# A change to a kernel

A Trainium2 kernel in raw Bass. Each change is traced through the code before it is run; then its result is given, and at the end why.

## The inputs

The reference program's inputs, by name, type and shape:

~~~text
x: float32 [1, 128, 256]
ctx_1024: float32 [1, 12544, 256]
mask_BxS2_bk1: bool [1, 12544]
mask_BxS2_ff1: float32 [1, 12544]
mask_BxSxS2_ik1: int32 [1, 128, 12544]
L0_xattn_w_kv: float32 [256, 2048]
L0_xattn_w_q: float32 [256, 1024]
L0_xattn_w_out1: float32 [1024, 256]
L0_xattn_w_out2: float32 [256, 256]
L0_xattn_gamma: float32 [256]
L0_attn_decay_logit: float32 []
L0_attn_out_scale: float32 []
L0_attn_q_scale: float32 [256]
L0_attn_k_scale: float32 [256]
L0_ffn_router_w: float32 [16, 256]
L0_ffn_router_bias: float32 [16]
L0_ffn_bank_mag: float32 [16, 256, 512]
L0_ffn_bank_freq: float32 [16, 256, 512]
L0_ffn_bank_phase: float32 [16, 512]
L0_ffn_bank_down: float32 [16, 512, 256]
L0_ffn_norm_w: float32 [256]
L1_xattn_Wq: float32 [256, 512]
L1_xattn_Wkv: float32 [256, 1024]
L1_xattn_Wo: float32 [512, 256]
L1_xattn_ln_x_g: float32 [256]
L1_xattn_ln_x_b: float32 [256]
L1_xattn_ln_l_g: float32 [256]
L1_xattn_ln_l_b: float32 [256]
L1_xattn_ln_o_g: float32 [256]
L1_xattn_ln_o_b: float32 [256]
L1_attn_ln_g: float32 [256]
L1_attn_ln_b: float32 [256]
L1_attn_mh_g: float32 [8, 64]
L1_attn_mh_b: float32 [8, 64]
L1_attn_W_up_l: float32 [512, 256]
L1_attn_b_up_l: float32 [512]
L1_attn_W_up_r: float32 [512, 256]
L1_attn_b_up_r: float32 [512]
L1_attn_W_down: float32 [256, 512]
L1_attn_b_down: float32 [256]
L1_attn_conv_w: float32 [4]
L1_attn_conv_b: float32 []
L1_attn_W_skip: float32 [512, 512]
L1_attn_b_skip: float32 [512]
L1_attn_W_i: float32 [8, 512]
L1_attn_b_i: float32 [8]
L1_attn_W_f: float32 [8, 512]
L1_attn_b_f: float32 [8]
L1_attn_W_o: float32 [512, 512]
L1_attn_b_o: float32 [512]
L1_attn_W_q: float32 [512, 512]
L1_attn_b_q: float32 [512]
L1_attn_W_k: float32 [512, 512]
L1_attn_b_k: float32 [512]
L1_attn_W_v: float32 [512, 512]
L1_attn_b_v: float32 [512]
L1_ffn_wr: float32 [256]
L1_ffn_br: float32 []
L1_ffn_W1: float32 [8, 256, 1024]
L1_ffn_b1: float32 [8, 1024]
L1_ffn_W2: float32 [8, 1024, 256]
L1_ffn_b2: float32 [8, 256]
L2_xattn_wq: float32 [256, 256]
L2_xattn_wk: float32 [256, 256]
L2_xattn_wv: float32 [256, 256]
L2_xattn_ln_gamma: float32 [256]
L2_xattn_ln_beta: float32 [256]
L2_xattn_dense_w: float32 [256, 256]
L2_xattn_dense_b: float32 [256]
L2_attn_W_qkv: float32 [256, 768]
L2_attn_W_o: float32 [256, 256]
L2_ffn_gate_w: float32 [8, 256]
L2_ffn_fc1_w: float32 [8, 1024, 256]
L2_ffn_fc1_b: float32 [8, 1, 1024]
L2_ffn_fc2_w: float32 [8, 1024, 256]
L2_ffn_fc2_b: float32 [8, 1, 256]
L3_attn_Wq: float32 [256, 256]
L3_attn_bq: float32 [256]
L3_attn_Wk: float32 [256, 256]
L3_attn_bk: float32 [256]
L3_attn_Wv: float32 [256, 256]
L3_attn_bv: float32 [256]
L3_attn_Wo: float32 [256, 256]
L3_attn_bo: float32 [256]
L3_ffn_g_info: float32 [12, 2, 256]
L3_ffn_W_qkv: float32 [256, 768]
L3_ffn_W_proj: float32 [256, 256]
L3_ffn_b_proj: float32 [256]
~~~

## The kernel

This version passes the check below. Parts that the changes do not touch are left out, as marked.

~~~python
from contextlib import ExitStack
import concourse.bass as bass
from concourse import mybir
ALU = mybir.AluOpType
ACT = mybir.ActivationFunctionType
# ... lines 6 to 11 stand in the diff
DC = D // 128
S2 = 12544
CH = 896
CT = CH // 128
HALF = CH // 2
# ... lines 17 to 23 stand in the diff
BUFFER = 4096
HELD = 3 * S2
class Stage:
    resting = []
    def __init__(self, nc, name, fast=0, held=0):
        self.fast, self.arena_size = fast, ARENA - fast - held
        self.nc, self.name, self.ctx, self.sems = nc, name, ExitStack(), {}
    def __enter__(self):
        self.ctx.__enter__()
        self.arena = self.ctx.enter_context(self.nc.sbuf_tensor(f"{self.name}_sbuf", [128, self.arena_size], F32))
        if self.fast:
            self.fast_arena = self.ctx.enter_context(self.nc.sbuf_tensor(f"{self.name}_fast", [128, self.fast], F32R))
# ... lines 36 to 40 left out
        for sem in Stage.resting:
# ... lines 42 to 46 left out
    def sb(self, name, shape, dt=F32):
        n = 1
        for d in shape[1:]:
            n *= d
        if dt == F32R:
            assert self.used_fast + n <= self.fast, f"{self.name}: no room for {name}"
            v = self.fast_arena[0:shape[0], self.used_fast:self.used_fast + n]
            self.used_fast += n
        else:
            assert self.used + n <= self.arena_size, f"{self.name}: no room for {name}"
            v = self.arena[0:shape[0], self.used:self.used + n]
            self.used += n
            if dt != F32:
                v = v.bitcast(dt)
        names = "abcd"[:len(shape) - 1]
        if len(names) > 1:
            v = v.rearrange(f"p ({' '.join(names)}) -> p {' '.join(names)}", **dict(zip(names, shape[1:])))
        return v
    def ps(self, name, banks=1):
        at = self.banks
# ... lines 67 to 69 left out
    def sem(self, name):
        if name not in self.sems:
            self.sems[name] = self.nc.alloc_semaphore(f"{self.name}_{name}")
        return self.sems[name]
# ... lines 74 to 85 left out
def linker(eng, sem, base=0):
    count = [0]
    def link(ins):
        count[0] += 1
        ins.then_inc(sem, 1)
        eng.wait_ge(sem, base + count[0])
    link.count = count
# ... lines 93 to 118 left out
        self.s, self.x, self.ident, self.ps = s, x, ident, ps
# ... lines 120 to 139 left out
def finish(eng, ins, sem, n=1):
    ins.then_inc(sem, 1)
    eng.wait_ge(sem, n)
def pe_transposes(pe, ps, src, ident, n=DC):
    for c in range(n):
        mm = pe.transpose(ps[:, c * 128:(c + 1) * 128], src[:, c * 128:(c + 1) * 128], ident[:, :])
# ... lines 146 to 148 left out
        mm = pe.matmul(out, lhsT(c), rhs(c), start=(c == 0), stop=(c == n - 1))
    return mm
def first_parts(A):
    raw, mean, rstd = A["soon"][:, 0:2 * CH], A["soon"][:, 2 * CH:3 * CH], A["soon"][:, 3 * CH:4 * CH]
    weights = A["soon"][:, 4 * CH:SOON].rearrange("p (w c e) -> p w c e", w=3, c=DC)
    return raw.rearrange("p (c k) -> p c k", c=DC), mean, rstd, [weights[:, i, :, :] for i in range(3)]
class FirstParts:
    def __init__(self, s, A):
        self.A = A
        s.hand_on(A, "raw_in", "mean_in", "rstd_in", "wq_in", "wk_in", "wv_in")
    def sp(self, sp):
        A = self.A
        raw, mean, rstd, weights = first_parts(A)
        sp.dma_start(raw, A["ctxT"][:, :, 0:CH]).then_inc(A["sems"]["raw_in"], 16)
        for name, dst in (("mean", mean), ("rstd", rstd)):
            sp.dma_start(dst, A["ctx_" + name][0:CH].partition_broadcast(128)).then_inc(A["sems"][name + "_in"], 16)
        for name, dst in zip(("wq", "wk", "wv"), weights):
            sp.dma_start(dst, A["L1_xattn_" + name]).then_inc(A["sems"][name + "_in"], 16)
class ProjectedAttention:
    HD = 64
    RING = 8
    def __init__(self, s, H, A, prefix, ident, scale, keysT_dram, mask_dram=None, tail=None, parts_dram=None, side=None,
                 norm_dram=None, decay=None):
        self.s, self.H, self.A, self.prefix, self.ident, self.scale = s, H, A, prefix, ident, scale
        self.keysT_dram, self.mask_dram, self.tail, self.parts_dram = keysT_dram, mask_dram, tail, parts_dram
        self.side, self.norm_dram, self.decay = side, norm_dram, decay
        self.P, self.E = H // 2, H * self.HD
        self.N = NCH + (1 if tail is not None else 0)
        self.M = self.P * self.N
        E, P = self.E, self.P
        self.raw = s.sb("raw", [128, DC, CH]) if norm_dram is None else first_parts(A)[0]
# ... lines 180 to 191 left out
        flat = [self.pT[:, :, :, :, :].rearrange("p a b c d -> p (a b c d)"), pair]
        self.flat = flat[0].rearrange("p (n k) -> p n k", k=T)
# ... lines 194 to 203 left out
        self.outT, self.acc = s.sb("outT", [128, T]), s.sb("acc", [128, H, self.HD])
        self.l, self.far = s.sb("l", [128, H]), s.sb("far", [128, 1])
        self.negm = s.sb("negm", [128, 2, H])
# ... lines 207 to 209 left out
            self.bias = s.sb("bias", [128, 2, CH])
        else:
            self.bias = s.sb("bias", [128, 1, CH])
# ... lines 213 to 216 left out
        self.ps_o = s.ps("o")[:, 0:T]
# ... lines 218 to 233 left out
        uses = [("k", 0, i) for i in range(len(self.halves(0)))]
# ... lines 235 to 241 left out
        self.slot = {use: i % 3 for i, use in enumerate(uses)}
        self.before = {use: uses[i - 3] for i, use in enumerate(uses) if i >= 3}
    @staticmethod
    def tiles(n):
        return CT if n < NCH else 1
    def halves(self, n):
# ... lines 248 to 258 left out
    def wait(self, eng, name, count):
        if count > 0:
            eng.wait_ge(self.s.sem(name), count)
# ... lines 262 to 298 left out
            eng.wait_ge(s.sem("bias"), ahead)
# ... lines 300 to 304 left out
    def sp_scatter(self, sp, m):
        s, j = self.s, m % 2
        sp.wait_ge(s.sem("blocks"), 2 * m + 2)
        self.wait(sp, f"pT_in{j}", m // 2 * 16)
# ... lines 309 to 324 left out
            sp.wait_ge(s.sem("bias"), n)
# ... lines 326 to 330 left out
        sp.dma_start(self.raw_mask[:, :], self.mask_dram[n * CH:(n + 1) * CH].partition_broadcast(128)).then_inc(self.s.sem("mask_in"), 16)
# ... lines 332 to 348 left out
    def pe_queries(self, pe, nxT, nxT_sem, count=1):
# ... lines 350 to 357 left out
    def pe_slot(self, pe, *use):
        if use in self.before:
            kind, i, half = self.before[use]
# ... lines 361 to 371 left out
    def pe_keys(self, pe, m, i):
# ... lines 373 to 379 left out
        lo, width = self.halves(n)[i]
# ... lines 381 to 412 left out
        for i, (lo, width) in enumerate(self.halves(n)):
# ... lines 414 to 427 left out
    def pe_values(self, pe, m):
# ... lines 429 to 436 left out
        for t in range(self.tiles(n)):
            for c in range(4):
                at = pr % 4 * T + 32 * c
# ... lines 440 to 446 left out
        pe.transpose(self.ps_o, self.outT[:, :], self.ident[:, :]).then_inc(s.sem("turn"), 1)
# ... lines 448 to 481 left out
    def act_keys(self, act, m, i):
        s = self.s
        lo, width = self.halves(m // self.P)[i]
# ... lines 485 to 524 left out
        (high, _), raw = {"wk": (self.wk, self.wk_raw), "wv": (self.wv, self.wv_raw),
                          "side": (self.side.w, self.side_raw) if self.side is not None else (None, None)}[name]
# ... lines 527 to 589 left out
    def dve_keys(self, dve, m, i):
        s = self.s
        lo, width = self.halves(m // self.P)[i]
# ... lines 593 to 607 left out
            dve.wait_ge(s.sem("bias"), n + 1)
        bias = self.bias[:, n % 2 if self.mask_dram is not None else 0, 0:parts * width]
# ... lines 610 to 638 left out
        dve.wait_ge(s.sem("turn"), m + 1)
# ... lines 640 to 645 left out
                                     op0=ALU.mult, op1=ALU.add).then_inc(s.sem("acc"), 1)
# ... lines 647 to 674 left out
        dve.wait_ge(s.sem("acc"), 2 * self.M)
# ... lines 676 to 714 left out
            pool.wait_ge(s.sem("mask_in"), (n + 1) * 16)
            pool.tensor_scalar(self.bias[:, n % 2, :], self.raw_mask[:, :], 1.0, -FAR, ALU.subtract, ALU.mult).then_inc(s.sem("bias"), 1)
        else:
            pool.memset(self.bias[:, n % 2, 0:T], 0.0).then_inc(s.sem("bias"), 1)
# ... lines 719 to 753 left out
    def pe_outputs(self, pe, ps):
        s, P = self.s, self.P
        flat = self.flat
# ... lines 757 to 768 left out
    def dve_outputs(self, dve):
        s, P = self.s, self.P
        flat = self.flat
# ... lines 772 to 774 left out
class ContextSide:
# ... lines 776 to 778 left out
        self.s, self.A = s, A
# ... lines 780 to 791 left out
    def wait(self, eng, name, count):
        if count > 0:
            eng.wait_ge(self.s.sem(name), count)
# ... lines 795 to 803 left out
        s, A = self.s, self.A
# ... lines 805 to 850 left out
        for _ in range(3):
# ... lines 852 to 888 left out
    def dve_end(self, dve, link):
        s, kv = self.s, self.A["kv_sum"]
        dve.wait_ge(s.sem("summed"), NCH)
        for c, v, one, square in ((0, 2, 0, 1), (1, 0, 128, 129)):
            cut, total = slice(c * 128, (c + 1) * 128), self.total[:, c, :]
# ... lines 894 to 897 left out
    def pool_start(self, pool):
        s = self.s
        pool.wait_ge(s.sem("side_mask_in"), 16)
        mask = self.beta[:, 0:NCH * CT]
# ... lines 902 to 954 left out
        self.s, self.A = s, A
# ... lines 956 to 1014 left out
                       pattern=[[-1, 128]], channel_multiplier=1).then_inc(s.sem("ident"), 1)
    pool.wait_ge(s.sem("ident"), 1)
# ... lines 1017 to 1036 left out
def stage_l0_xattn(nc, A, x, ident):
    H = 16
# ... lines 1039 to 1064 left out
            pe.wait_ge(s.sem("ident"), 1)
# ... lines 1066 to 1108 left out
def stage_l1_xattn(nc, A, x, ident):
    H = 8
# ... lines 1111 to 1172 left out
def stage_l2_xattn(nc, A, x, ident):
    with Stage(nc, "l2x", held=HELD + SMALL) as s:
        keys = LastKeys(s, A)
        raw = keys.raw(8)
        first = FirstExperts(s, A, "L2_ffn_", expert_buffers(A["ahead"]))
        wq, wd, g, b, bd, _, _ = small_weights(A)
# ... lines 1179 to 1221 left out
        def _(dve):
# ... lines 1223 to 1227 left out
            dve.tensor_tensor(kvd[:, :, 128:136], hm[:, :].unsqueeze(1).to_broadcast([128, DC, 8]),
                              kv[:, :, 128:129].to_broadcast([128, DC, 8]), ALU.mult).then_inc(s.sem("kvd"), 1)
# ... lines 1230 to 1242 left out
            for c in range(DC):
                dve.tensor_tensor(att[:, c * 128:(c + 1) * 128].rearrange("p (h e) -> p h e", h=8),
                                         num[:, c, 0:128].rearrange("p (h e) -> p h e", h=8),
                                         den[:, c, :].unsqueeze(2).to_broadcast([128, 8, 16]), ALU.mult).then_inc(s.sem("att"), 1)
# ... lines 1247 to 1254 left out
def small_weights(A):
    sizes, places, at = (DC * D, DC * D, D, D, D, 3 * DC * D, DC * D), [], 0
# ... lines 1257 to 1263 left out
        self.A = A
        s.hand_on(A, "wq_in", "wd_in", "g_in", "b_in", "bd_in", "w_qkv_in", "w_out_in")
    def sp(self, sp):
        A = self.A
# ... lines 1268 to 1274 left out
class LastKeys:
    def __init__(self, s, A):
        self.s, self.A = s, A
        self.early = range(8)
        self.late = range(8, NCH)
    def raw(self, n=4):
        return self.s.sb("raw_mask", [128, n, CH], I32)
    def load_mask(self, sp, raw, chunks):
        s = self.s
        for i, n in enumerate(chunks):
            if i >= raw.shape[1]:
                sp.wait_ge(s.sem("bias"), i - raw.shape[1] + 1)
            sp.dma_start(raw[:, i % raw.shape[1], :], self.A["mask_ik1"][:, n * CH:(n + 1) * CH]).then_inc(
                s.sem(f"raw_in{i % raw.shape[1]}"), 16)
    def act_mask(self, act, raw, chunks):
        s = self.s
        for i, n in enumerate(chunks):
            act.wait_ge(s.sem(f"raw_in{i % raw.shape[1]}"), i // raw.shape[1] * 16 + 16)
            act.activation(self.A["key_bias"][:, n * CH:(n + 1) * CH], raw[:, i % raw.shape[1], :], ACT.Copy, scale=NEG, bias=-NEG).then_inc(
                s.sem("bias"), 1)
def stage_l3_xattn(nc, A, x, ident):
    H, P, SEG, NS = 16, 8, 14, 7
    R = 8
    SEGS = [(0, 0, 2), (0, 2, 6), (0, 6, NCH)] + [(g, 0, NCH) for g in range(1, P)]
    size = [(c1 - c0) * CT // 2 for _, c0, c1 in SEGS]
    first = [sum(size[:i]) for i in range(len(SEGS) + 1)]
    units = [(i, n, a) for i, (_, c0, c1) in enumerate(SEGS) for n in range(c0, c1) for a in range(2)]
    unit0 = [sum(2 * (c1 - c0) for _, c0, c1 in SEGS[:i]) for i in range(len(SEGS) + 1)]
    accs = [2 if i == 0 or SEGS[i][1] == 0 else 3 for i in range(len(SEGS))]
    placed = {}
    for i in range(1, len(SEGS)):
        todo = range(unit0[i], unit0[i + 1])
        rate = min(1.5, (size[i - 1] - 1.5) / len(todo))
        for j, k in enumerate(todo):
            placed.setdefault(first[i - 1] + int(j * rate), []).append(k)
    phases = []
    for i, n in enumerate(size):
# ... lines 1312 to 1322 stand in the diff
        xn = flat("xn", D)
# ... lines 1324 to 1330 stand in the diff
        kept, diff, alpha = s.sb("kept", [128, 3, 2]), s.sb("diff", [128, 2, 2]), s.sb("alpha", [128, 2, 2])
        outT, acc = s.sb("outT", [128, T]), s.sb("acc", [128, H, 32])
        att = xn[:, :].rearrange("p (h e) -> p h e", e=16)
        ps_s = [s.ps(f"s{i}", 2) for i in range(2)]
        ps_t = [s.ps(f"t{i}") for i in range(3)]
        ps_o = s.ps("o")
        block = s.block()
        def wait(eng, name, count):
            if count > 0:
                eng.wait_ge(s.sem(name), count)
        uses, due, last = [("queries", 0)], None, None
        for i, groups, ends in phases:
# ... lines 1343 to 1348 stand in the diff
        uses.append(("turn", len(SEGS) - 1))
        slot = {use: i % 3 for i, use in enumerate(uses)}
        before = {use: uses[i - 3] for i, use in enumerate(uses) if i >= 3}
# ... lines 1352 to 1359 stand in the diff
                j, lo = g % 2, seg * SEG * T
                if g < 2:
                    sp.wait_ge(s.sem(f"k_ones{g}"), seg + 1)
                for part, b in (("ctx_high", 0), ("ctx_low", 1), ("ctx_high", 2)):
                    sp.dma_start(kst[j][b:128:4, lo:lo + SEG * T].bitcast(F32),
                                 A[part][32 * g:32 * g + 32, lo:lo + SEG * T]).then_inc(s.sem(f"k_in{j}{seg}"), 16)
            def values(q):
                g, seg = divmod(q, NS)
# ... lines 1368 to 1376 stand in the diff
                keys(1, seg)
            for q in range(P * NS):
                if q + 2 < P * NS:
                    values(q + 2)
# ... lines 1381 to 1386 stand in the diff
            for g in range(P):
                mm = pe.transpose(ps_s[g // 4][:, 0, (g % 4) * T:(g % 4 + 1) * T],
                                  wide[:, g, :, :, :].rearrange("p a r b -> p (a r b)"), ident[:, :])
# ... lines 1390 to 1392 left out
            pe.wait_ge(s.sem("eye"), 2)
            def loaded(g, seg):
                pe.wait_ge(s.sem(f"k_in{g % 2}{seg}"), (g // 2 + 1) * 48)
            def scores(k):
# ... lines 1397 to 1399 left out
                wait(pe, f"max{a}", k // 2)
                for h in range(2):
                    lo = n * CH + h * HALF
                    mm = pe.matmul(ps_s[a][:, h, 0:HALF], qs[:, g, a, :], kst[g % 2][:, lo:lo + HALF], start=True, stop=True)
                mm.then_inc(s.sem(f"scores{a}"), 1)
            def queries(i):
                b = slot["queries", i]
                wait_slot(pe, ("queries", i))
                pe.wait_ge(s.sem("m"), i + 1)
                pe.transpose(ps_t[b][:, 0:T], wide[:, SEGS[i][0], :, :, :].rearrange("p a r b -> p (a r b)"),
                             ident[:, :]).then_inc(s.sem("qb_ps"), 1)
            def tiles(i, u):
                g, b = SEGS[i][0], slot["tiles", u]
                wait_slot(pe, ("tiles", u))
# ... lines 1414 to 1435 stand in the diff
                pe.wait_ge(s.sem("outT"), i + 1)
                pe.transpose(ps_t[b][:, 0:T], outT[:, :], ident[:, :]).then_inc(s.sem("out_ps"), 1)
            for k in range(unit0[1]):
                scores(k)
            queries(0)
            due, last = None, None
            for i, groups, ends in phases:
                for u in groups:
                    tiles(i, u)
                    for k in placed.get(u, []):
# ... lines 1446 to 1451 stand in the diff
                    for u in last[1]:
                        values(last[0], u)
                due, last = last[0] if last is not None and last[2] else None, (i, groups, ends)
            for u in last[1]:
                values(last[0], u)
            turn(last[0])
        @block.scalar
        def _(act):
# ... lines 1460 to 1466 left out
            for i in range(2):
                act.activation(eye[:, i, :], ident[:, :], ACT.Copy).then_inc(s.sem("eye"), 1)
# ... lines 1469 to 1474 left out
            for seg in range(2, NS):
                ones(0, seg)
            for i, groups, ends in phases:
# ... lines 1478 to 1484 stand in the diff
                if accs[i] == 3 and groups[0] == first[i]:
                    act.wait_ge(s.sem("diff"), i)
                    act.activation(alpha[:, i - 1, :], diff[:, i - 1, :], ACT.Exp).then_inc(s.sem("alpha"), 1)
        @block.gpsimd
        def _(pool):
            pool.memset(wide[:, :, :, :, :], 0.0).then_inc(s.sem("cleared"), 1)
            pool.memset(qs[:, :, :, :].bitcast(F32), 0.0).then_inc(s.sem("cleared"), 1)
            pool.memset(qb[:, :, :, :].bitcast(F32), 0.0).then_inc(s.sem("cleared"), 1)
# ... lines 1493 to 1495 left out
            def largest(i):
# ... lines 1497 to 1500 left out
                wait(pool, "qb_ps", i if accs[i] == 3 else 0)
                link(pool.tensor_copy(w[0].bitcast(F32R), negm[:, 0, :]))
                link(pool.tensor_tensor(rest[:, 0, :], negm[:, 0, :], w[0], ALU.subtract))
                link(pool.tensor_copy(w[1].bitcast(F32R), rest[:, 0, :]))
# ... lines 1505 to 1510 stand in the diff
                pool.wait_ge(s.sem(f"v_in{q % 2}"), (q // 2 + 1) * 16)
                wait(pool, "values", (q - 1) * 7)
                pool.tensor_copy(v[:, q % 2, :, :, 0:16], v_in[:, q % 2, :, :, :]).then_inc(s.sem("v"), 1)
            pool.wait_ge(s.sem("v_ones"), 2)
# ... lines 1515 to 1526 stand in the diff
            link(dve.memset(far[:, :], -FAR))
            dve_moments(dve, link, x[:, :], st[:, :], mv, 1e-5, s.sem("x_var"))
            dve_rescale(dve, link, xn[:, :], x[:, :], mv, s.sem("x_var"), s.sem("x_std"), s.sem("xn"))
# ... lines 1530 to 1537 left out
            def largest(k):
                i, n, a = units[k]
                start = n == SEGS[i][1]
                if start:
                    wait(dve, "m", i)
# ... lines 1543 to 1549 stand in the diff
                dve.wait_ge(s.sem("qb_ps"), i + 1)
                dve.wait_ge(s.sem("cleared"), 3)
# ... lines 1552 to 1557 stand in the diff
                mine = acc[:, 2 * g:2 * g + 2, :]
                parts = ps_t[b][:, 0:T].rearrange("p (h a e) -> p h a e", h=2, a=2)
                if accs[i] == 3:
                    dve.wait_ge(s.sem("alpha"), i)
                    dve.wait_ge(s.sem("acc"), done)
                    for a in range(2):
                        dve.scalar_tensor_tensor(out=acc[:, 2 * g + a, :], in0=acc[:, 2 * g + a, :], scalar=alpha[:, i - 1, a:a + 1],
                                                 in1=parts[:, 0, a, :], op0=ALU.mult, op1=ALU.add).then_inc(s.sem("acc"), 1)
                else:
                    dve.tensor_copy(mine, parts[:, 0, :, :]).then_inc(s.sem("acc"), 1)
                dve.wait_ge(s.sem("acc"), done + accs[i] - 1)
                dve.tensor_tensor(mine, mine, parts[:, 1, :, :], ALU.add).then_inc(s.sem("acc"), 1)
            def out(i):
                dve.wait_ge(s.sem("values"), first[i + 1])
                wait(dve, "out_ps", i)
                dve.tensor_copy(outT[:, :], ps_o[:, 0:T]).then_inc(s.sem("outT"), 1)
            for k in range(unit0[1]):
                largest(k)
            queries(0)
            due, last = None, None
            for i, groups, ends in phases:
# ... lines 1579 to 1586 stand in the diff
                    out(last)
                due, last = last, i if ends else None
            out(last)
            turn(last)
            dve.wait_ge(s.sem("acc"), sum(accs))
            link = linker(dve, s.sem("dve_end"))
            link(dve.reciprocal(att[:, :, :], acc[:, :, 16:32]))
            link(dve.tensor_tensor(att[:, :, :], att[:, :, :], acc[:, :, 0:16], ALU.mult))
            link(dve.tensor_tensor(x[:, :], x[:, :], att[:, :, :].rearrange("p h e -> p (h e)"), ALU.add))
def add_cols(a, n):
    return a.unsqueeze(2).to_broadcast([a.shape[0], a.shape[1], n])
# ... lines 1598 to 1635 left out
class SmallHeads:
    H, HD = 16, 16
    def __init__(self, s, A, x, ident, w_dram, bias=None, q_scale=1.0, w=None):
        self.s, self.A, self.ident, self.w_dram, self.bias_dram, self.q_scale = s, A, ident, w_dram, bias, q_scale
        self.w = s.sb("w_qkv", [128, DC, 3 * D]) if w is None else w
        self.bias = s.sb("b_qkv", [128, 3 * D]) if bias else None
# ... lines 1642 to 1665 left out
        for lo, hi, ps in ((0, 512, self.ps_a[:, :]), (512, 768, self.ps_b[:, 0:D])):
# ... lines 1667 to 1695 left out
class PairedValues:
# ... lines 1697 to 1699 left out
    def slot(self, w):
# ... lines 1701 to 1703 left out
    def act(self, act, v):
        s = self.s
        act.wait_ge(s.sem("v_clear"), 1)
        for w in range(2):
            act.activation(self.slot(w), v.rearrange("p (i w e) -> p i w e", w=2, e=16)[:, :, w, :], ACT.Copy).then_inc(s.sem("v_pairs"), 1)
# ... lines 1709 to 1728 left out
class OutProjection:
    def __init__(self, s, A, x, ident, w_dram, ps_t, ps_o, bias=None, w=None):
        self.s, self.A, self.x, self.ident, self.w_dram, self.bias_dram = s, A, x, ident, w_dram, bias
        self.ps_t, self.ps_o = ps_t, ps_o
        self.w, self.yT = s.sb("w_out", [128, DC, D]) if w is None else w, s.sb("yT", [128, DC, T])
        self.y = s.sb("y", [128, D])
        self.bias = s.sb("b_out", [128, D]) if bias else None
# ... lines 1736 to 1739 left out
    def pe_turned(self, pe, yT):
# ... lines 1741 to 1743 left out
        pe_dense(pe, self.ps_o[:, 0:D], lambda c: yT[:, c, :], lambda c: self.w[:, c, :]).then_inc(s.sem("out_ps"), 1)
# ... lines 1745 to 1748 left out
    def pe(self, pe):
        s = self.s
        pe.wait_ge(s.sem("y_ready"), 1)
        pe_transposes(pe, self.ps_t, self.y, self.ident).then_inc(s.sem("yT_ps"), 1)
        pe.wait_ge(s.sem("w_out_in"), 16)
        pe.wait_ge(s.sem("yT"), 1)
        pe_dense(pe, self.ps_o[:, 0:D], lambda c: self.yT[:, c, :], lambda c: self.w[:, c, :]).then_inc(s.sem("out_ps"), 1)
    def dve(self, dve, link):
        s, x = self.s, self.x
        dve.wait_ge(s.sem("yT_ps"), 1)
        dve.tensor_copy(self.yT[:, :, :], cols(self.ps_t)).then_inc(s.sem("yT"), 1)
# ... lines 1760 to 1764 left out
def stage_l2_attn(nc, A, x, ident):
    with Stage(nc, "l2a", held=HELD + SMALL) as s:
        keys = LastKeys(s, A)
        raw = keys.raw(3)
        buffers = expert_buffers(A["ahead"])
        first = FirstExperts(s, A, "L2_ffn_", buffers + l2_buffers(A), len(buffers))
# ... lines 1771 to 1803 left out
        def _(dve):
# ... lines 1805 to 1819 left out
            for g in range(4):
                dve.wait_ge(s.sem("scores"), g + 1)
                dve.tensor_tensor(st[:, g, :, :], cols(hd.ps_h[g], 4),
                                  A["causal"][:, :].unsqueeze(1).to_broadcast([128, 4, T]), ALU.mult).then_inc(s.sem("st"), 1)
# ... lines 1824 to 1829 left out
    def dve(self, dve, link, src, bias=None):
# ... lines 1831 to 1850 left out
class SmallValues:
# ... lines 1852 to 1854 left out
    def pe(self, pe, ready, count):
        s, hd = self.s, self.hd
        for g in range(4):
            pe.wait_ge(ready, count(g))
# ... lines 1859 to 1908 left out
def stage_l3_ffn(nc, A, x, ident):
    REG = 5
    R = 16 * REG
    with Stage(nc, "l3f") as s:
# ... lines 1913 to 1923 left out
        negm, l = s.sb("negm", [128, 16]), s.sb("l", [128, 16])
# ... lines 1925 to 2103 left out
    for at in range(0, region.shape[1] // BUFFER * BUFFER, BUFFER):
# ... lines 2105 to 2110 left out
    def __init__(self, s, A, prefix, buffers, first=0):
        self.A, self.prefix, self.buffers, self.first = A, prefix, buffers, first
        s.hand_on(A, *[f"{w}_in{e}" for e in range(first, len(buffers)) for w in ("w1", "w2")])
    def sp(self, sp):
        A = self.A
# ... lines 2116 to 2119 left out
class SlottedExperts:
# ... lines 2121 to 2123 left out
        self.s, self.A, self.x, self.ident, self.prefix = s, A, x, ident, prefix
        self.first, self.spill = first, spill
# ... lines 2126 to 2140 left out
        self.ps_x, self.ps_h, self.ps_t = ([s.ps(f"ps_{n}{i}") for i in range(2)] for n in "xht")
# ... lines 2142 to 2153 left out
        s, A, p = self.s, self.A, self.prefix
# ... lines 2155 to 2214 left out
    def pe_turned(self, pe, g):
        s, R = self.s, self.rows(g)
# ... lines 2217 to 2238 left out
    def pe_back(self, pe):
        s = self.s
        pe.wait_ge(s.sem("gated"), 1)
        for g in range(self.G):
            R = self.rows(g)
            mm = pe.transpose(self.ps_k[0:R, g * T:(g + 1) * T], self.gated[:, g * T:g * T + R], self.ident[:, :])
        mm.then_inc(s.sem("back_ps"), 1)
    def pe_out(self, pe):
        s = self.s
        pe.wait_ge(s.sem("back"), self.G)
        for g in range(self.G):
            R = self.rows(g)
# ... lines 2251 to 2257 left out
    def act_group(self, act, g):
        s, R = self.s, self.rows(g)
# ... lines 2260 to 2265 left out
    def act_back(self, act):
        s = self.s
        act.wait_ge(s.sem("back_ps"), 1)
        for g in range(self.G):
            R = self.rows(g)
# ... lines 2271 to 2275 left out
    def dve_hidden(self, dve, g):
        s, R = self.s, self.rows(g)
# ... lines 2278 to 2282 left out
    def dve_down(self, dve, g):
        s, R = self.s, self.rows(g)
# ... lines 2285 to 2295 left out
def stage_l1_ffn(nc, A, x, ident):
    E, SPILL = 8, 3
    with Stage(nc, "l1f", held=HELD + SMALL) as s:
# ... lines 2299 to 2307 left out
        fl32, z, slot = s.sb("fl32", [128, 1]), s.sb("z", [128, 1]), s.sb("slot", [128, 2])
        extra = s.sb("extra", [128, 4, 2 * E])
        over, past, tb = s.sb("over", [128, E]), s.sb("past", [128, SPILL, E]), s.sb("tb", [128, 1])
        count = s.sb("count", [128, SPILL])
# ... lines 2312 to 2407 left out
def stage_l2_ffn(nc, A, x, ident):
    E = 8
    with Stage(nc, "l2f", held=HELD) as s:
# ... lines 2411 to 2419 left out
        ok, at, base, slot = s.sb("ok", [128, 2, E]), s.sb("at", [128, 2, E]), s.sb("base", [128, E]), s.sb("slot", [128, 2])
# ... lines 2421 to 2495 left out
def stage_l0_ffn(nc, A, x, ident):
# ... lines 2497 to 2503 left out
    with Stage(nc, "l0f", held=SOON) as s:
# ... lines 2505 to 2512 left out
        sp_, pos, mag = s.sb("sp", [128, 2, 2, F]), s.sb("pos", [128, 2, 2, F]), s.sb("mag", [128, 3, 2, F])
# ... lines 2514 to 2517 left out
        acc, sq = s.sb("acc", [128, D]), s.sb("sq", [128, D])
        ps_m, ps_f = [s.ps(f"ps_m{j}") for j in range(2)], [s.ps(f"ps_f{j}") for j in range(2)]
        ps_t, ps_y = s.ps("ps_t"), [s.ps(f"ps_y{j}") for j in range(2)]
# ... lines 2521 to 2577 left out
                        pe.wait_ge(s.sem("acc"), (n - 1) * 2 + j + 1)
# ... lines 2579 to 2623 left out
        def _(dve):
# ... lines 2625 to 2630 left out
            def turned(n):
# ... lines 2632 to 2635 left out
                for j in range(2):
                    for f in range(FC):
                        at = slice(f * T, (f + 1) * T)
# ... lines 2639 to 2666 left out
                        dve.wait_ge(s.sem("acc"), e)
                    dve.scalar_tensor_tensor(out=acc[:, :], in0=ps_y[j][:, 0:D], scalar=gate[:, e:e + 1],
                                             in1=acc[:, :], op0=ALU.mult, op1=ALU.add).then_inc(s.sem("acc"), 1)
# ... lines 2670 to 2707 left out
            dve.wait_ge(s.sem("acc"), E)
# ... lines 2709 to 2718 left out
def stage_l1_attn(nc, A, x, ident):
    H, HD, I = 8, 64, 512
# ... lines 2721 to 2724 left out
    with Stage(nc, "mls", held=AHEAD + BUFFER) as s:
        first = FirstExperts(s, A, "L1_ffn_", expert_buffers(A["ahead"]) + expert_buffers(A["experts0"]))
# ... lines 2727 to 2746 left out
        halves, far = s.sb("halves", [128, 2]), s.sb("far", [128, T])
# ... lines 2748 to 2752 left out
        P = [s.ps(f"P{n}") for n in range(8)]
# ... lines 2754 to 2778 left out
        def _(pool):
# ... lines 2780 to 2783 left out
            pool.affine_select(out=halves[:, 0:1], in_=A["ones"][:, 0:1], compare_op=ALU.is_ge, fill=0.0, base=HD - 1,
                               pattern=[[0, 1]], channel_multiplier=-1).then_inc(s.sem("halves"), 1)
            pool.affine_select(out=halves[:, 1:2], in_=A["ones"][:, 0:1], compare_op=ALU.is_ge, fill=0.0, base=-HD,
                               pattern=[[0, 1]], channel_multiplier=1).then_inc(s.sem("halves"), 1)
        @block.tensor
        def _(pe):
# ... lines 2790 to 2831 left out
            for c in range(IC):
                for odd in range(2):
                    lo = HD * odd
# ... lines 2835 to 2838 left out
            pe.wait_ge(s.sem("halves"), 2)
# ... lines 2840 to 3008 left out
def more_layouts(i, out):
# ... lines 3010 to 3015 left out
    for n in "gb":
        out[f"L1_xattn_x_{n}_cols"] = i["L1_xattn_ln_x_" + n].reshape(DC, 128).T
    out["L1_xattn_ln_l_cols"] = np.stack([i["L1_xattn_ln_l_" + n].reshape(DC, 128).T for n in "gb"], 1)
    for n in ("ln_o_g", "ln_o_b"):
        out["L1_xattn_" + n] = i["L1_xattn_" + n]
# ... lines 3021 to 3026 stand in the diff
    for n in ("ln_gamma", "ln_beta", "dense_b"):
        out["L2_xattn_" + n] = i["L2_xattn_" + n]
    out["L0_attn_decay_logit"] = i["L0_attn_decay_logit"].reshape(1)
    out["L0_attn_out_scale"] = i["L0_attn_out_scale"].reshape(1)
    out["L0_attn_q_scale"] = i["L0_attn_q_scale"].reshape(DC, 128).T
    out["L0_attn_k_scale"] = i["L0_attn_k_scale"].reshape(DC, 128).T
# ... lines 3033 to 3078 left out
def program(nc, A, stages):
    Stage.resting = []
    with ExitStack() as ctx:
        x = ctx.enter_context(nc.sbuf_tensor("x", [T, D], F32))
        ident = ctx.enter_context(nc.sbuf_tensor("ident", [128, 128], F32))
# ... lines 3084 to 3097 left out
        for stage in [*stages, stage_store]:
            if stage is stage_l0_ffn:
                A["soon"], A["sems"] = soon.enter_context(nc.sbuf_tensor("soon", [128, SOON], F32)), {}
            if stage is stage_l1_attn:
                soon.close()
                ahead_at = -(-nc.sbuf_base // 32) * 32
                A["ahead"], A["sems"] = held.enter_context(nc.sbuf_tensor("ahead", [128, AHEAD], F32)), {}
                experts_at = -(-nc.sbuf_base // 32) * 32
                A["experts0"] = held.enter_context(nc.sbuf_tensor("experts0", [128, BUFFER], F32))
            if stage is stage_l1_ffn:
# ... lines 3108 to 3114 stand in the diff
                A["kst"] = [nc.alloc_sbuf_tensor_at("last_keys0", [128, S2], F32R, offset=experts_at)]
                A["kst"].append(nc.alloc_sbuf_tensor_at("last_keys1", [128, S2], F32R, offset=ahead_at))
            stage(nc, A, x, ident)
# ... lines 3118 to 3120 left out
def chunked(a, p=128):
    import numpy as np
    a = np.asarray(a)
    return np.ascontiguousarray(a.reshape(-1, p, a.shape[-1]).transpose(1, 0, 2))
# ... lines 3125 to 3144 left out
    arrays, A = {}, {}
    for name, a in layouts(inputs).items():
        arrays[f"in_{name}"] = a
        A[name] = nc.dram_tensor(f"in_{name}", a.shape, mybir.dt.from_np(a.dtype), kind="ExternalInput").ap()
# ... lines 3149 to 3152 left out
~~~

## The check

Each version is built for the chip and then run in the instruction-level simulator with its race detector on. The run must end, and the outputs must be finite and agree with the reference within bounds. A version can fail by a data race, a semaphore race, a deadlock, NaN or inf, wrong values, a read of memory that it has not written, or a refusal by the build. The simulator fills memory that was never written with NaN and refuses most reads of bytes that still belong to an earlier tile.

## Change 1, to the kernel above

~~~diff
--- before.py
+++ after.py
@@ -6,6 +6,7 @@
 AX = mybir.AxisListType
 F32 = mybir.dt.float32
 I32 = mybir.dt.int32
+BF16 = mybir.dt.bfloat16
 F32R = mybir.dt.float32r
 T = 128
 D = 256
@@ -17,7 +18,7 @@
 NCH = S2 // CH
 ARENA = 52080
 FAR = -2.0 ** 100
-NEG = 954.0 * 2 ** 20
+NEG = 952.0 * 2 ** 20
 AHEAD = S2
 SOON = 4 * CH + 3 * DC * 512
 SMALL = 2 * DC * D + 3 * D + 4 * DC * D
@@ -1312,11 +1313,21 @@
         parts = max(1, round(n / 4))
         for j in range(parts):
             phases.append((i, range(first[i] + j * n // parts, first[i] + (j + 1) * n // parts), j == parts - 1))
-    fast = P * 2 * T + 2 * 2 * T + 2 * T
+    fast = P * 2 * T + 2 * 2 * T
+    HEAD = 49
+    halves = [(n * CH + lo, k) for n in range(NCH) for lo, k in ((0, 4), (4 * T, 3))]
+    inner = [u for i, n in enumerate(size) for u in range(first[i], first[i + 1] - 3) if u >= HEAD]
+    cut_pool = {u: j + 1 for j, u in enumerate(u for u in inner if (u - HEAD) % 7 in (0, 4))}
+    cut_dve = {u: j + 1 for j, u in enumerate(u for u in inner if (u - HEAD) % 7 == 2)}
+    cut = {**cut_pool, **cut_dve}
+    open_step = {first[2] + 2 * j: j for j in range(len(halves))}
     with Stage(nc, "l3x", fast=fast, held=HELD) as s:
-        kst, bias = A["kst"], A["key_bias"]
+        kst, bias, opened = A["kst"], A["key_bias"], A["open_keys"]
         qs, qb = s.sb("qs", [128, P, 2, T], F32R), s.sb("qb", [128, 2, 2, T], F32R)
-        eye = s.sb("eye", [128, 2, T], F32R)
+        eye = s.sb("eye", [128, T]).bitcast(BF16).rearrange("p (a t) -> p a t", a=2)
+        shut = s.sb("shut", [128, T])
+        shutT = s.sb("shutT", [128, T // 2]).bitcast(BF16)
+        raw = [s.sb(f"raw{j}", [128, k, T], I32) for j, k in enumerate((4, 3))]
         st, mv = s.sb("x_st", [128, 6]), s.sb("x_mv", [128, 4])
         def flat(name, n):
             return s.sb(name, [128, n])
@@ -1324,7 +1335,7 @@
         wide = flat("wide", P * 128).rearrange("p (g a r b) -> p g a r b", g=P, a=2, r=16)
         v_in = flat("v_in", 2 * SEG * 32).rearrange("p (j t a e) -> p j t a e", j=2, t=SEG, a=2)
         v = flat("v", 2 * SEG * 64).rearrange("p (j t a e) -> p j t a e", j=2, t=SEG, a=2)
-        p = flat("p", R * 4 * T).rearrange("p (r j a t) -> p r j a t", r=R, j=2, a=2)
+        p = flat("p", R * 4 * T).rearrange("p (r a h t) -> p r a h t", r=R, h=2, a=2)
         junk = s.sb("junk", [128, 2, CH])
         qh = junk[:, 0, 0:D]
         far, negm, rest = s.sb("far", [128, 1]), s.sb("negm", [128, 2, 2]), s.sb("rest", [128, 2, 2])
@@ -1343,6 +1354,8 @@
             uses += [("tiles", u) for u in groups]
             if ends and i + 1 < len(SEGS):
                 uses.append(("queries", i + 1))
+            if ends and i == 1:
+                uses.append(("shut", 0))
             if due is not None:
                 uses.append(("turn", due))
             due, last = last, i if ends else None
@@ -1352,8 +1365,13 @@
         def wait_slot(pe, use):
             if use in before:
                 kind, i = before[use]
-                name, count = {"queries": ("qb", 2 * i + 2), "tiles": ("p", i + 1), "turn": ("acc", sum(accs[:i + 1]))}[kind]
+                name, count = {"queries": ("qb", 2 * i + 2), "tiles": ("p", i + 1), "turn": ("acc", sum(accs[:i + 1])), "shut": ("shutT", 1)}[kind]
                 pe.wait_ge(s.sem(name), count)
+        def open_pairs(u):
+            lo = u % 49 * 2 * T
+            return opened[:, lo:lo + 2 * T].unsqueeze(1).to_broadcast([128, 2, 2 * T])
+        def opened_by(u):
+            return sum(at < u % 49 * 2 * T + 2 * T for at, _ in halves)
         @block.sync
         def _(sp):
             def keys(g, seg):
@@ -1368,9 +1386,16 @@
                 wait(sp, "v", q - 1)
                 sp.dma_start(v_in[:, q % 2, :, :, :].rearrange("p t a e -> p (t a e)"),
                              A["ctx_pairs"][:, g, seg * SEG * 32:(seg + 1) * SEG * 32]).then_inc(s.sem(f"v_in{q % 2}"), 16)
+            def mask(j):
+                lo, k = halves[j]
+                wait(sp, "opened", j - 1)
+                sp.dma_start(raw[j % 2][:, :, :].rearrange("p t q -> p (t q)"),
+                             A["mask_turned"][:, lo:lo + k * T]).then_inc(s.sem(f"mask_in{j % 2}"), 16)
             keys(0, 0)
             values(0)
             values(1)
+            mask(0)
+            mask(1)
             for seg in range(1, NS):
                 keys(0, seg)
             for seg in range(NS):
@@ -1381,6 +1406,9 @@
                 if q < (P - 2) * NS:
                     wait(sp, "tiles", (q + 1) * 7)
                     keys(q // NS + 2, q % NS)
+                for j in range(2, len(halves)):
+                    if max(q, 3) == (first[2] + 2 * j - 2) // 7 and (q >= 3):
+                        mask(j)
         @block.tensor
         def _(pe):
             pe.wait_ge(s.sem("wide"), 1)
@@ -1414,22 +1442,32 @@
                 pe.wait_ge(s.sem("qb"), 2 * i + 2)
                 for h in range(2):
                     t = 2 * (u % 49) + h
-                    pe.matmul(ps_t[b][:, h * 2 * T:(h + 1) * 2 * T], bias[:, t * T:(t + 1) * T],
-                              eye[:, :, :].rearrange("p a t -> p (a t)"), start=True, stop=False)
-                    mm = pe.matmul(ps_t[b][:, h * 2 * T:(h + 1) * 2 * T], kst[g % 2][:, t * T:(t + 1) * T],
-                                   qb[:, i % 2, :, :].rearrange("p a t -> p (a t)"), start=False, stop=True)
+                    out = ps_t[b][:, :].rearrange("p (a h t) -> p h a t", a=2, h=2)[:, h, :, :]
+                    if u not in cut:
+                        pe.matmul(out, bias[:, t * T:(t + 1) * T], eye, start=True, stop=False)
+                    mm = pe.matmul(out, kst[g % 2][:, t * T:(t + 1) * T], qb[:, i % 2, :, :], start=u in cut, stop=True)
                 mm.then_inc(s.sem("tiles"), 1)
             def values(i, u):
                 pe.wait_ge(s.sem("v"), u // 7 + 1)
-                pe.wait_ge(s.sem("p"), u + 1)
+                if u in cut_pool:
+                    pe.wait_ge(s.sem("cut_pool"), cut_pool[u])
+                elif u in cut_dve:
+                    pe.wait_ge(s.sem("cut_dve"), cut_dve[u])
+                else:
+                    pe.wait_ge(s.sem("p"), u + 1)
                 if u == first[i]:
                     wait(pe, "outT", i)
                 for h in range(2):
                     for a in range(2):
                         c = 2 * h + a
-                        mm = pe.matmul(ps_o[32 * c:32 * c + 32, 0:T], v[:, u // 7 % 2, u % 7 * 2 + h, a, :], p[:, u % R, h, a, :],
+                        mm = pe.matmul(ps_o[32 * c:32 * c + 32, 0:T], v[:, u // 7 % 2, u % 7 * 2 + h, a, :], p[:, u % R, a, h, :],
                                        start=(u == first[i]), stop=(u == first[i + 1] - 1))
                 mm.then_inc(s.sem("values"), 1)
+            def shut_rows():
+                b = slot["shut", 0]
+                wait_slot(pe, ("shut", 0))
+                pe.wait_ge(s.sem("shut"), 1)
+                pe.matmul(ps_t[b][:, 0:T], shut[:, :], ident[:, :], start=True, stop=True).then_inc(s.sem("shut_ps"), 1)
             def turn(i):
                 b = slot["turn", i]
                 wait_slot(pe, ("turn", i))
@@ -1446,6 +1484,8 @@
                         scores(k)
                 if ends and i + 1 < len(SEGS):
                     queries(i + 1)
+                if ends and i == 1:
+                    shut_rows()
                 if due is not None:
                     turn(due)
                 if last is not None:
@@ -1478,7 +1518,7 @@
                 for u in groups:
                     act.wait_ge(s.sem("tiles"), u + 1)
                     wait(act, "values", u - R + 1)
-                    act.activation(p[:, u % R, :, :, :].rearrange("p h a t -> p (h a t)"), ps_t[slot["tiles", u]][:, :],
+                    act.activation(p[:, u % R, :, :, :].rearrange("p a h t -> p (a h t)"), ps_t[slot["tiles", u]][:, :],
                                    ACT.Exp).then_inc(s.sem("p"), 1)
                     if u % 2 == 1 and u // 2 < NS:
                         ones(1, u // 2)
@@ -1505,6 +1545,8 @@
                 if g == 0:
                     link(pool.tensor_copy(kept[:, i, :], negm[:, 0, :]))
                 pool.tensor_tensor(w[2], rest[:, 0, :], w[1], ALU.subtract).then_inc(s.sem("m"), 1)
+                if i == 2:
+                    pool.tensor_scalar(shut[:, :], negm[:, 0, 0:1].to_broadcast([128, T]), NEG / 2, None, ALU.is_gt).then_inc(s.sem("shut"), 1)
                 if accs[i] == 3:
                     pool.tensor_tensor(diff[:, i - 1, :], kept[:, i, :], kept[:, i - 1, :], ALU.subtract).then_inc(s.sem("diff"), 1)
             def copy(q):
@@ -1515,12 +1557,22 @@
             copy(0)
             pool.wait_ge(s.sem("wide"), 1)
             largest(0)
-            for q in range(P * NS):
+            def cut_tiles(u):
+                pool.wait_ge(s.sem("p"), u + 1)
+                pool.wait_ge(s.sem("opened"), opened_by(u))
+                tile = p[:, u % R, :, :, :].rearrange("p a h t -> p a (h t)")
+                pool.tensor_scalar(tile, tile, 1.0, None, ALU.min).then_inc(s.sem("bounded"), 1)
+                pool.wait_ge(s.sem("bounded"), cut_pool[u])
+                pool.tensor_tensor(tile, tile, open_pairs(u), ALU.mult).then_inc(s.sem("cut_pool"), 1)
+            copy(1)
+            for u in range(first[-1]):
+                if u >= 16 and u % 7 == 2 and u // 7 < P * NS:
+                    copy(u // 7)
                 for i in range(1, len(SEGS)):
-                    if 7 * q < first[i] <= 7 * q + 7:
+                    if u == first[i] - 2:
                         largest(i)
-                if q + 1 < P * NS:
-                    copy(q + 1)
+                if u in cut_pool:
+                    cut_tiles(u)
         @block.vector
         def _(dve):
             link = linker(dve, s.sem("dve"))
@@ -1543,7 +1595,7 @@
                 dve.wait_ge(s.sem(f"scores{a}"), k // 2 + 1)
                 wait(dve, f"max{a}", k // 2)
                 dve.tensor_tensor_reduce(junk[:, a, :].rearrange("p (i c) -> p i c", i=2), ps_s[a][:, :, 0:HALF],
-                                         bias[:, n * CH:(n + 1) * CH].bitcast(F32).rearrange("p (i c) -> p i c", i=2), -1.0,
+                                         bias[:, n * CH:(n + 1) * CH].rearrange("p (i c) -> p i c", i=2), -1.0,
                                          negm[:, n % 2, a:a + 1] if n > 0 else far[:, :], ALU.add, ALU.min,
                                          accum_out=negm[:, 1 - n % 2, a:a + 1]).then_inc(s.sem(f"max{a}"), 1)
             def queries(i):
@@ -1552,6 +1604,20 @@
                 b = slot["queries", i]
                 dve.tensor_copy(qb[0:64, i % 2, 0, :], ps_t[b][0:64, 0:T]).then_inc(s.sem("qb"), 1)
                 dve.tensor_copy(qb[64:128, i % 2, 1, :], ps_t[b][64:128, 0:T]).then_inc(s.sem("qb"), 1)
+            def shut_rows():
+                dve.wait_ge(s.sem("shut_ps"), 1)
+                dve.tensor_copy(shutT, ps_t[slot["shut", 0]][:, 0:T]).then_inc(s.sem("shutT"), 1)
+            def cut_tiles(u):
+                dve.wait_ge(s.sem("p"), u + 1)
+                dve.wait_ge(s.sem("opened"), opened_by(u))
+                tile = p[:, u % R, :, :, :].rearrange("p a h t -> p a (h t)")
+                dve.tensor_tensor(tile, tile, open_pairs(u), ALU.min).then_inc(s.sem("cut_dve"), 1)
+            def open_keys(j):
+                lo, k = halves[j]
+                dve.wait_ge(s.sem(f"mask_in{j % 2}"), (j // 2 + 1) * 16)
+                dve.wait_ge(s.sem("shutT"), 1)
+                dve.tensor_tensor(opened[:, lo:lo + k * T].rearrange("p (t q) -> p t q", t=k), raw[j % 2][:, :, :],
+                                  shutT.unsqueeze(1).to_broadcast([128, k, T]), ALU.max).then_inc(s.sem("opened"), 1)
             def turn(i):
                 g, b, done = SEGS[i][0], slot["turn", i], sum(accs[:i])
                 dve.wait_ge(s.sem("out_ps"), i + 1)
@@ -1579,8 +1645,14 @@
                 for u in groups:
                     for k in placed.get(u, []):
                         largest(k)
+                    if u in open_step:
+                        open_keys(open_step[u])
+                    if u - 2 in cut_dve:
+                        cut_tiles(u - 2)
                 if ends and i + 1 < len(SEGS):
                     queries(i + 1)
+                if ends and i == 1:
+                    shut_rows()
                 if due is not None:
                     turn(due)
                 if last is not None:
@@ -3021,6 +3093,7 @@
     out["mask_bk1"] = i["mask_BxS2_bk1"][0].astype(np.int32)
     out["mask_ff1"] = i["mask_BxS2_ff1"][0].reshape(-1, 128).T
     out["mask_ik1"] = i["mask_BxSxS2_ik1"][0]
+    out["mask_turned"] = i["mask_BxSxS2_ik1"][0].T.reshape(-1, 128, T).transpose(1, 0, 2).reshape(128, -1)
     out["L2_xattn_wq"] = chunked(i["L2_xattn_wq"])
     out["L2_xattn_wkv"] = chunked(np.concatenate([i["L2_xattn_wk"], i["L2_xattn_wv"]], 1))
     out["L2_xattn_dense_w"] = chunked(i["L2_xattn_dense_w"])
@@ -3108,7 +3181,8 @@
                 A["experts"] = held.enter_context(nc.sbuf_tensor("experts", [128, 2 * S2 - BUFFER], F32))
                 A["small"] = small.enter_context(nc.sbuf_tensor("small", [128, SMALL], F32))
             if stage is stage_l2_xattn:
-                A["key_bias"] = nc.alloc_sbuf_tensor_at("key_bias", [128, S2], F32R, offset=experts_at + 4 * S2)
+                A["key_bias"] = nc.alloc_sbuf_tensor_at("key_bias", [128, S2], BF16, offset=experts_at + 4 * S2)
+                A["open_keys"] = nc.alloc_sbuf_tensor_at("open_keys", [128, S2], BF16, offset=experts_at + 6 * S2)
             if stage is stage_l2_ffn:
                 small.close()
             if stage is stage_l3_xattn:
~~~

### Trace

1. Diff walk.
- Header: `BF16` added; `NEG` becomes 952·2^20.
- Setup: `fast` loses 2·T; `HEAD`, `halves`, `cut_pool`, `cut_dve`, `open_step` are new.
- Buffers: `eye` becomes bf16 in the plain arena; `shut`, `shutT`, `raw` are new; `p` becomes (a h t).
- Slots: `uses` gains ("shut", 0), released by `shutT`.
- SP: `mask(j)` loads `raw[j % 2]` on `mask_in0/1`.
- PE: the bias matmul is skipped for cut tiles, `values` waits on the cut semaphores, `shut_rows` is added.
- ACT: p layout only.
- Pool: `shut`, `cut_tiles` and a new copy schedule.
- DVE: bf16 bias read, `shut_rows`, `cut_tiles`, `open_keys`.
- Host: `mask_turned`; `key_bias` halves to bf16 and `open_keys` takes the other half.

2. Constants. `SEGS` gives sizes 7, 14, 28, 49 (seven times), so `first` = 0, 7, 21, 49, 98, and so on to 392. `halves` has 28 entries. `open_step` maps u = 21+2j to j, from 21 to 75. `unit0[3]` is 28, since segments 0 to 2 hold 4+8+16 units.

3. Space. Fast: qs 2048 + qb 512 = 2560 = `fast`. Plain arena: 52080−2560−37632 = 11888 words. The printed allocations are eye 128, shut 128, shutT 64, raw 896, st and mv 10, xn 256, wide 1024, v_in 896, v 1792, p 4096, junk 1792, far/negm/rest 9, kept/diff/alpha 14, outT 128, acc 512. They total 11745, leaving 143 words (572 bytes). `key_bias` occupies 4·S2 to 6·S2 bytes and `open_keys` 6·S2 to 8·S2, which is exactly the old extent.

4. Values. 952 = 119·8 fits bf16's mantissa, so the bias is exactly 0 or −NEG. The bias matmul has bf16 on both sides and opens the group; the kst matmul adds to it. For a cut tile `start=u in cut` is true. In one bank the h=0 group is finished before h=1 clears bits, and the Trainium skill's PSUM page says that clearing touches bits, not data. The strided output covers 2×128 columns of one bank. Cut tiles take min with 1 and multiply by 0/1, or take min with 0/1; both give zero for a masked key. An Exp overflow would need a fully masked row; the data is not printed.

5. Does the late read of negm race? Pool signals "m", then reads `negm[:, 0, 0:1]` into `shut`. DVE next overwrites negm for segment 3, first placed at u=21. Before that, DVE `shut_rows` at the end of segment 1 waits `shut_ps`, PE waits "shut", and Pool increments "shut" on that very read. The chain orders it.

6. Pool order. `copy(2)` sits at u=16, then u=23, 30, up to `copy(55)` at u=387: all 56 are present. `copy(q)` waits values ≥ 7(q−1), whose tiles need only cuts already earlier in Pool's order. `largest(3)` at u=47 follows the last placement for segment 3, at 21+25 = 46. No cycle here.

7. SP loads. `mask(0)` and `mask(1)` are issued early. For j ≥ 2 the load is issued in the loop at q = (19+2j)//7, after `wait(sp, "tiles", (q + 1) * 7)`. The consumer is DVE `open_keys(j)` at u = 21+2j, waiting `mask_in{j % 2}` ≥ (j//2+1)·16. Question: can PE reach tile 7q+6 while DVE stands at the first mask of round q?

8. What limits PE. After `tiles(i, u)` PE runs `scores(k)` for units placed at u, and each does `wait(pe, f"max{a}", k // 2)`. Units alternate a, so `scores(k)` needs DVE's `largest(k-2)`. For segment 3 the rate is (28−1.5)/28 = 0.9464, and unit 28+j is placed at 21+int(0.9464·j).

9. q=3: `mask(2)` waits tiles ≥ 28; DVE stands at u=25 with units j ≤ 5 done. PE runs tile 26, scores j=6 (needs j=4, done), then tile 27. The count is 28, so SP proceeds.

10. q=4: the first mask is j=5, since 29//7 = 4, consumed at u=31. SP needs tiles ≥ 35. DVE has done units j ≤ 11 (11·0.9464 = 10.41, u=31). PE: scores j=12 at u=32 needs j=10; j=13 at u=33 needs j=11; tile 34 is issued before scores j=14. The count reaches 35, with nothing to spare. `mask(6)` and `mask(7)` follow in the same round.

11. q=5: the first mask is j=8, since 35//7 = 5. SP first waits tiles ≥ 42, i.e. tile 41. DVE consumes `mask(8)` at u=37 and waits `mask_in0` ≥ 80; only j=0, 2, 4, 6 have been loaded, which gives 64. At u=37 DVE has first run the unit placed there, j=17 (16.09), then blocks in `open_keys(8)`.

12. PE meanwhile. Placements: j=18 (17.04) and j=19 (17.98) at u=38, j=20 (18.93) at u=39, j=21 (19.87) at u=40. At u=38, scores j=18 needs j=16 and scores j=19 needs j=17, both done. At u=39 tile 39 goes out (count 40), then scores j=20, k=48, waits max0 ≥ 24. Even units finished by DVE are k=0 to 44, which is 23. Unit k=46 (j=18) is placed at u=38, behind the blocked `open_keys(8)`.

13. So the ring is: DVE waits for `mask(8)`; SP issues it only after tiles ≥ 42; PE stands at 40 behind scores k=48; that waits for DVE's `largest(46)`. Could another path break it? `mask(8)` is issued in no other place, `tiles` is incremented only by `tiles()`, and `max0` only by DVE's `largest`. The keys wait applies, since 5 < (P−2)·NS = 42. All of these lines are printed. The three waits sit in in-order engine streams, so timing does not matter.

14. Remaining places. `mask_turned` reshapes to [128 keys, 98 tiles, 128 queries] and matches `opened`. `raw` sizes 4 and 3 alternate with `halves`. `raw` reuse waits opened ≥ j−1, matching the read by `open_keys(j-2)`. The slot order in `uses` (tiles, queries, shut, turn) is the order in which PE issues them.

15. Weighing. Space, values and the negm read close. The wait cycle of steps 11 to 13 is certain on every schedule and is met in the last stage near tile 39, before any cut tile (u ≥ 49) is computed. The forecast is a hang: SP, DVE and PE wait on each other.

Verdict before the run: it deadlocks (chance of passing: 4 in 100).

### Result

The version deadlocked.

~~~text
DeadlockException: Deadlock detected!
simulate(): machine quiescent with 10 timeline(s) still parked — deadlock:
  Core 0: PE waits for DVE, DVE waits for SP, SP waits for PE.
  Core 0: PE is stuck at I-33013 (Matmult, kernel.py:1431): l3x_max0 (Sem151) is 23 and must be >= 24. DVE I-41803 (ISA, kernel.py:1597) would add 1, but comes 4 instructions after I-39915, where DVE is stuck; 88 more instructions would add to it.
  Core 0: DVE is stuck at I-39915 (EventSemaphore, just before kernel.py:1619): l3x_mask_in0 (Sem126) is 64 and must be >= 80. SP I-32074 (DMACopy, kernel.py:1392) would add 16, but comes 3 instructions after I-32070, where SP is stuck; 9 more instructions would add to it.
  Core 0: SP is stuck at I-32070 (DMACopy, kernel.py:1382): l3x_tiles (Sem143) is 40 and must be >= 42. PE I-33020 (Matmult, kernel.py:1448) would add 1, but comes 6 instructions after I-33013, where PE is stuck; 351 more instructions would add to it.
  Core 0: ACT is stuck at I-37897 (EventSemaphore, just before kernel.py:1521): l3x_tiles (Sem143) is 40 and must be >= 41. PE I-33020 (Matmult, kernel.py:1448) would add 1, but comes 6 instructions after I-33013, where PE is stuck; 351 more instructions would add to it.
  Core 0: PL is stuck at I-39017 (TensorCopy, kernel.py:1555): l3x_values (Sem179) is 33 and must be >= 35. PE I-33030 (Matmult
~~~

## Trying a fix

Steps 11 to 13 found it: l3x_max0 23 against 24 (PE), l3x_mask_in0 64 against 80 (DVE), l3x_tiles 40 against 42 (SP). A repair must issue each round's masks before that round's tiles wait; moving the printed mask loop does so for all rounds.

~~~diff
--- before.py
+++ after.py
@@ -1402,4 +1402,7 @@
                 keys(1, seg)
             for q in range(P * NS):
+                for j in range(2, len(halves)):
+                    if max(q, 3) == (first[2] + 2 * j - 2) // 7 and (q >= 3):
+                        mask(j)
                 if q + 2 < P * NS:
                     values(q + 2)
@@ -1407,7 +1410,4 @@
                     wait(sp, "tiles", (q + 1) * 7)
                     keys(q // NS + 2, q % NS)
-                for j in range(2, len(halves)):
-                    if max(q, 3) == (first[2] + 2 * j - 2) // 7 and (q >= 3):
-                        mask(j)
         @block.tensor
         def _(pe):
~~~

Round q's masks now need only tiles >= 7q, while their first consumer stands at u >= 7q+2, so PE can supply that count. The new risk is that `values(q + 2)` and `keys` wait behind `opened`, at most DVE step 7q+4; that step needs value copies only up to q, loaded two rounds earlier. All 28 masks remain. The cut tiles and their numerics have not yet run, so a hidden second fault remains possible. Chance of passing: 77 in 100.

The patched version passed the check.

The run confirms that the wait cycle is gone and the check passes; no run was made on a chip. The patch cures the fault, but also puts `values(q + 2)` behind `mask`, giving up some early issue that a place between `values` and the tiles wait would keep. "must issue each round's masks before that round's tiles wait" is too strong: rounds 3 and 4 got through behind theirs.

## Why change 1 failed

The rule comes from the code: a load must not wait in SP's order on progress that needs the load. Before the change this loop held only `values` and `keys`, and DVE ran its placed `largest` units with no wait on a mask load between them.

The circular waits are in the program itself, so a chip would hang too (not run); the Trainium skill's hang page lists unsatisfiable semaphore waits as a cause.

The trace in hindsight. The forecast was right, by the true cause. Steps 11 to 13 decided it, and their counts match the message.

Some statements are false or too strong. Step 15: "is met in the last stage". `for stage in [*stages, stage_store]` always runs `stage_store` afterwards, so l3x is not last.

Step 6: "need only cuts already earlier in Pool's order" leaves out the tiles of `cut_dve`. For example, `copy(9)` waits for 56 values, which include tile 51, and DVE makes that cut.

Step 4: "both give zero for a masked key" does not hold in a row that `shut` marks as fully masked, because `open_keys` takes the max with `shutT` and so sets every key of that row to 1. Its "An Exp overflow would need a fully masked row" is too strong: a cut tile skips the bias matmul, so a masked key whose score lies far enough above the row's largest open score would overflow too. The patched version keeps the cut code and passed, so its outputs were finite and within bounds. That pass likewise shows no failure from the space, negm and Pool-order points closed in steps 3, 5 and 6.

To carry over. When loads are added to a queue that already waits on another engine's progress, compute for each load the highest count it sits behind. Check that the counting engine can reach that count while the load's consumer is still blocked, for every load and not only the first rounds.
